# A change to a kernel

A Trainium2 kernel in raw Bass. Each change is traced through the code before it is run; then its result is given, and at the end why.

## The inputs

From the reference program:

~~~python
kernel_name = 'mk_cond_seq_d2_seqx_r4_797be2'
~~~

The reference program's inputs, by name, type and shape:

~~~text
x: float32 [8, 256, 256]
cond_256: float32 [8, 64]
fside_BxS_0: float32 [8, 256]
L0_cond_Wd: float32 [128, 256]
L0_cond_bd: float32 [128]
L0_cond_Wu: float32 [256, 128]
L0_cond_bu: float32 [256]
L0_cond_Wdd: float32 [32768, 64]
L0_cond_bdd: float32 [32768]
L0_cond_Wdu: float32 [32768, 64]
L0_cond_bdu: float32 [32768]
L1_cond_W_t1: float32 [256, 64]
L1_cond_b_t1: float32 [256]
L1_cond_W_t2: float32 [256, 256]
L1_cond_b_t2: float32 [256]
L1_cond_W_c: float32 [1536, 256]
L1_cond_b_c: float32 [1536]
L1_cond_W_qkv: float32 [768, 256]
L1_cond_b_qkv: float32 [768]
L1_cond_W_o: float32 [256, 256]
L1_cond_b_o: float32 [256]
L1_cond_W_f1: float32 [1024, 256]
L1_cond_b_f1: float32 [1024]
L1_cond_W_f2: float32 [256, 1024]
L1_cond_b_f2: float32 [256]
~~~

## The kernel

This version passes the check below. Parts that the changes do not touch are left out, as marked.

~~~python
import concourse.bass as bass
from concourse import mybir
from contextlib import ExitStack
FP32 = mybir.dt.float32
F32R = mybir.dt.float32r
ALU = mybir.AluOpType
ACT = mybir.ActivationFunctionType
AX = mybir.AxisListType
B = 8
P = 256
D = 256
BN = 128
HC = 64
NH, DH = 16, 16
F = 1024
KT = D // 128
TT = P // 128
FT = F // 128
EPS = 1e-5
DELTA_SCALE = 0.1
G, HALF, PP = 2, 2, 4
SET = G * HALF
STK = 3 * DH
MROW = 2 * STK
STACK_DMAS = HALF
STACK_PARTS = ((0, 1, 2), (0, 2, 1))
KH = 2
NCHUNK = 16
CHUNK = 2048
RING = 3
C_BD, C_BT1, C_BT2, C_EMB = 0, 1, 3, 5
C_BC = C_EMB + KT * B
C_BQKV = C_BC + 8 * B
C_BF1 = C_BQKV + 6 * B
C_END = C_BF1 + FT * B
T_G1, T_QB, T_KB, T_VB, T_G2, T_F1 = 0, 2, 4, 6, 8, 10
NPAR = 18
NPAR_A = 6
SM_STEPS = NH // 2 * TT
ST_STEPS = NH
SET_STEPS = ST_STEPS // SET
AHEAD = 2
S_BANKS = 3
B_Q, B_K, B_V = 1, 2, 0
M0, M1 = 3, 4
VAL = 5
X, Y = 6, 7
F1_BANKS = (Y, X, Y, X)
MAX_BANKS = (M0, M1)
MAX_BANKS_0 = (M0, M1, X, Y)
def build(nc, x_tok, x_feat, cols_in, hbd_in, ident_in, base_in, small_w, wc_in, wqkv_in, wf1_in, wdelta_in,
          wf2_in, wo_in, rows_in, bcrow_in, out):
    ctx = ExitStack()
    with ctx:
        def sb(name, shape, dt=FP32):
            return ctx.enter_context(nc.sbuf_tensor(name, shape, dt))
        def sem(name):
            return ctx.enter_context(nc.semaphore(name))
# ... lines 59 to 65 left out
        probs = [ring[:, i, :].rearrange("p (j t q) -> p j t q", j=PP, t=TT) for i in range(2)]
        gelu_f = ring[:, 0, :].rearrange("p (f n) -> p f n", f=FT)
        a2y, h2T_f = [ring[:, 2, i * 512:(i + 1) * 512].rearrange("p (k n) -> p k n", k=KT) for i in (2, 3)]
        x2 = [ring[:, 2, i * 512:(i + 1) * 512].rearrange("p (t n) -> p t n", t=TT) for i in range(2)]
        g_hi = sb("g_hi", [128, FT, P], F32R)
        g_lo = sb("g_lo", [128, FT, P], F32R)
        qk_parts = g_hi[:, :, :].rearrange("p (w h g) n -> p w h g n", w=2, h=2)
        arena = sb("arena", [128, 6656])
        wc = arena[:, 0:3072].rearrange("p (k n) -> p k n", k=KT)
# ... lines 75 to 79 left out
        def tile(at):
            return arena[:, at:at + 512].rearrange("p (t n) -> p t n", t=2)
# ... lines 82 to 127 left out
        PS = ctx.enter_context(nc.psum_tensor("PS", [128, 8, 512], FP32))
        def bank(n):
            return PS[:, n, :]
        qk_scr = nc.dram_tensor("qk_scr", (2, HALF * PP, 3, DH, G * P), FP32).ap()
        a_scr = nc.dram_tensor("a_scr", (B, 2 * D), FP32).ap()
        x1_scr = nc.dram_tensor("x1_scr", (B, P, D), FP32).ap()
        (ld_const, ld_small, ld_wc, ld_wqkv, ld_wf1, ld_x, ld_xT, ld_a12, stored, a_saved) = map(sem, (
            "ld_const", "ld_small", "ld_wc", "ld_wqkv", "ld_wf1", "ld_x", "ld_xT", "ld_a12", "stored", "a_saved"))
        (ld_rows, ld_x2, x1_saved, h1T_f_ready, h2T_f_ready) = map(sem, (
            "ld_rows", "ld_x2", "x1_saved", "h1T_f_ready", "h2T_f_ready"))
        ld_ring = [sem(f"ld_ring{i}") for i in range(RING)]
        (delta_done, delta_copied, deltaT_done, delta_ready) = map(sem, (
            "delta_done", "delta_copied", "deltaT_done", "delta_ready"))
        (pe_cond, act_cond, dve_cond, w_hi, w_lo, init_done, pool_init, ones_set) = map(sem, (
            "pe_cond", "act_cond", "dve_cond", "w_hi", "w_lo", "init_done", "pool_init",
            "ones_set"))
        (xb_ready, wd_ready, pa_ready, pt_ready, down_done, relu_ready, up_done, x1_ready, st1_ready, rs1_ready,
         h1_ready, h1tr_done, h1T_hi, h1T_lo, q_done, q_hi, q_lo, k_done, k_hi, k_lo, v_done, v_ready) = map(sem, (
            "xb_ready", "wd_ready", "pa_ready", "pt_ready", "down_done", "relu_ready", "up_done", "x1_ready",
            "st1_ready", "rs1_ready", "h1_ready", "h1tr_done", "h1T_hi", "h1T_lo", "q_done", "q_hi", "q_lo",
            "k_done", "k_hi", "k_lo", "v_done", "v_ready"))
        (q_saved, k_saved, q_stacked, k_stacked, sm_done, sm_read, mtr_done, negmaxT_ready, m_stacked, st_done,
         exp_done, pv_done, o_copied, otr_done, rden_ready, o_ready, ontr_done, oT_hi, oT_lo, wo_done) = map(sem, (
            "q_saved", "k_saved", "q_stacked", "k_stacked", "sm_done", "sm_read", "mtr_done", "negmaxT_ready",
            "m_stacked", "st_done", "exp_done", "pv_done", "o_copied", "otr_done", "rden_ready", "o_ready",
            "ontr_done", "oT_hi", "oT_lo", "wo_done"))
        (abias_ready, x2base_ready, a1o_ready, x2_ready, st2_ready, rs2_ready, h2_ready, x2b_ready, h2tr_done, h2T_hi,
         h2T_lo, f1_done, gelu_done, g_hi_done, g_lo_done, f2_done, a2y_ready, x3_ready, ve1_ready, ve2_ready,
         bns1_ready, bns2_ready) = map(sem, (
            "abias_ready", "x2base_ready", "a1o_ready", "x2_ready", "st2_ready", "rs2_ready", "h2_ready", "x2b_ready",
            "h2tr_done", "h2T_hi", "h2T_lo", "f1_done", "gelu_done", "g_hi_done", "g_lo_done", "f2_done",
            "a2y_ready", "x3_ready", "ve1_ready", "ve2_ready",
            "bns1_ready", "bns2_ready"))
        def nth(b, n, k):
            return b * n + k
        def real(b):
            return not isinstance(b, int) or 0 <= b < B
        def later(b, n=1):
            return not isinstance(b, int) or b >= n
        def one(b):
            return b.unsqueeze(1).to_broadcast([128, TT, D])
        block = ctx.enter_context(nc.Block())
        @block.sync
        def _(sp):
            def load_chunk(n):
                if n >= RING:
                    if n - RING < NCHUNK:
                        sp.wait_ge(delta_done, n - RING + 1)
                src = wdelta_in[n] if n < NCHUNK else (wf1_in, wf2_in, wo_in)[n - NCHUNK]
                sp.dma_start(ring[:, n % RING, 0:src.shape[1]], src).then_inc(ld_ring[n % RING], 16)
            def load_front(b, par_):
                if later(b):
                    sp.wait_ge(down_done, nth(b, 1, 0))
                sp.dma_start(xT, x_feat[bass.ds(b, 1)].rearrange("o (k p) n -> p (o k) n", p=128)).then_inc(ld_xT, 16)
                if later(b, 2):
                    sp.wait_ge(x1_saved, nth(b - 1, 16, 0))
                    sp.wait_ge(h1_ready, nth(b - 1, 1, 0))
                sp.dma_start(x_in[par_], x_tok[bass.ds(b, 1)].rearrange("o (t p) n -> p (o t) n", p=128))\
                  .then_inc(ld_x, 16)
            def save_x1(b, par_):
                sp.wait_ge(x1_ready, nth(b, 1, 1))
                sp.dma_start(x1_scr[bass.ds(b, 1)].rearrange("o (t p) n -> p (o t) n", p=128), x_in[par_])\
                  .then_inc(x1_saved, 16)
            def store(b, par_):
                sp.wait_ge(x3_ready, nth(b, 1, 1))
                sp.dma_start(out[bass.ds(b, 1)].rearrange("o (t p) n -> p (o t) n", p=128), x2[par_])\
                  .then_inc(stored, 16)
            def load_residual(b, par_):
# ... lines 196 to 199 left out
                if not real(b + 2):
                    sp.wait_ge(x1_saved, nth(b, 16, 16))
                sp.dma_start(x2[par_], x1_scr[bass.ds(b, 1)].rearrange("o (t p) n -> p (o t) n", p=128))\
                  .then_inc(ld_x2, 16)
                sp.dma_start(a12[par_].rearrange("p t n -> p (t n)"),
                             a_scr[bass.ds(b, 1), :].to_broadcast([128, 2 * D])).then_inc(ld_a12, 16)
            def save_qk(b, w, hi, lo, saved, stacked):
                if later(b):
                    sp.wait_ge(stacked, nth(b, STACK_DMAS * 16, 0))
                first, second, last = STACK_PARTS[w]
                sp.wait_ge(hi, nth(b, 1, 1))
                for part in (first, second):
                    sp.dma_start(qk_scr[w, :, part], qk_parts[:, w, 0].rearrange("p g n -> p (g n)").bitcast(FP32))\
                      .then_inc(saved, 16)
                sp.wait_ge(lo, nth(b, 1, 1))
                sp.dma_start(qk_scr[w, :, last], qk_parts[:, w, 1].rearrange("p g n -> p (g n)").bitcast(FP32))\
                  .then_inc(saved, 16)
            def stack(b, w, dst, saved, done):
                sp.wait_ge(saved, nth(b, 48, 48))
                for half in range(HALF):
                    at = half * STK
                    to = dst[at:at + STK, half] if w == 0 else dst[at:at + STK]
                    sp.dma_start(to.rearrange("r j g n -> r j (g n)").bitcast(FP32),
                                 qk_scr[w, half * PP:(half + 1) * PP].rearrange("j part d n -> (part d) j n"))\
                      .then_inc(done, 16)
            def phase1(i, par_):
                if real(i + 2):
                    load_front(i + 2, par_)
                if real(i + 1):
                    save_qk(i + 1, 0, q_hi, q_lo, q_saved, q_stacked)
                if real(i):
                    sp.wait_ge(negmaxT_ready, nth(i, 1, 1))
                    sp.dma_start(q_stack[par_][MROW:MROW + 1].rearrange("o a j g n -> o (a j g) n").bitcast(FP32),
                                 negmaxT[:, :].bitcast(FP32)).then_inc(m_stacked, 16)
                if real(i + 1):
                    save_qk(i + 1, 1, k_hi, k_lo, k_saved, k_stacked)
                    stack(i + 1, 0, q_stack[1 - par_], q_saved, q_stacked)
                    stack(i + 1, 1, k_stack[1 - par_], k_saved, k_stacked)
            def phase2(i, par_):
                if real(i - 2):
                    store(i - 2, par_)
                if real(i):
                    load_residual(i, par_)
                if real(i + 2):
                    save_x1(i + 2, par_)
            sp.dma_start(cols[:, :], cols_in).then_inc(ld_const, 16)
            sp.dma_start(hbd[:, :, :], hbd_in).then_inc(ld_const, 16)
# ... lines 247 to 266 left out
                load_chunk(n)
            sp.wait_ge(dve_cond, 3)
            sp.dma_start(a_scr, a_sb[:, :]).then_inc(a_saved, 16)
            save_x1(0, 0)
            save_qk(0, 0, q_hi, q_lo, q_saved, q_stacked)
            save_qk(0, 1, k_hi, k_lo, k_saved, k_stacked)
            sp.wait_ge(pool_init, 5)
            stack(0, 0, q_stack[0], q_saved, q_stacked)
            stack(0, 1, k_stack[0], k_saved, k_stacked)
            load_front(2, 0)
            save_x1(1, 1)
            save_qk(1, 0, q_hi, q_lo, q_saved, q_stacked)
            save_qk(1, 1, k_hi, k_lo, k_saved, k_stacked)
            stack(1, 0, q_stack[1], q_saved, q_stacked)
            stack(1, 1, k_stack[1], k_saved, k_stacked)
            sp.wait_ge(negmaxT_ready, 1)
            sp.dma_start(q_stack[0][MROW:MROW + 1].rearrange("o a j g n -> o (a j g) n").bitcast(FP32),
                         negmaxT[:, :].bitcast(FP32)).then_inc(m_stacked, 16)
            sp.wait_ge(a_saved, 16)
            sp.wait_ge(w_lo, 4)
# ... lines 287 to 298 left out
        def _(pool):
            def rstd(b, st_ready, mv, ve, ve_ready, rs, rs_ready):
# ... lines 301 to 303 left out
                pool.tensor_tensor(rs[:, :], ve[:, :], neghalf[:, :], ALU.pow).then_inc(rs_ready, 1)
            def biased(b, par_):
                pool.wait_ge(ld_x, nth(b, 16, 16))
                pool.tensor_tensor(x_in[par_], x_in[par_], one(rows[:, 0, :]), ALU.add).then_inc(xb_ready, 1)
            def rstd_front(b):
                rstd(b, st1_ready, mv1, ve1, ve1_ready, rs1, rs1_ready)
            def residual(b, par_):
                if later(b):
                    pool.wait_ge(x2b_ready, nth(b, 1, 0))
                pool.wait_ge(ld_a12, nth(b, 16, 16))
                pool.tensor_tensor(a1bo, a12[par_][:, 0, :], rows[:, 1, :], ALU.mult).then_inc(abias_ready, 1)
                pool.tensor_tensor(a2bf2, a12[par_][:, 1, :], rows[:, 2, :], ALU.mult).then_inc(abias_ready, 1)
                pool.wait_ge(ld_x2, nth(b, 16, 16))
                pool.wait_ge(abias_ready, nth(b, 2, 1))
                pool.tensor_tensor(x2[par_], x2[par_], one(a1bo), ALU.add).then_inc(x2base_ready, 1)
            def residual_end(b, par_):
                rstd(b, st2_ready, mv2, ve2, ve2_ready, rs2, rs2_ready)
                pool.wait_ge(h2_ready, nth(b, 1, 1))
                pool.wait_ge(abias_ready, nth(b, 2, 2))
                pool.tensor_tensor(x2[par_], x2[par_], one(a2bf2), ALU.add).then_inc(x2b_ready, 1)
            def mlp_end(c, par_):
                pool.wait_ge(a2y_ready, nth(c, 1, 1))
                pool.wait_ge(x2b_ready, nth(c, 1, 1))
                pool.tensor_tensor(x2[par_], x2[par_], a2y, ALU.add).then_inc(x3_ready, 1)
            def low(b, lo, whole, hi, ready, lo_ready):
                pool.wait_ge(ready, nth(b, 1, 1))
                pool.tensor_tensor(lo[:, :, :], whole, hi[:, :, :].bitcast(FP32), ALU.subtract).then_inc(lo_ready, 1)
            def phase1(i, par_):
                if real(i - 1):
                    residual(i - 1, 1 - par_)
                if real(i + 2):
                    biased(i + 2, par_)
                if real(i - 1):
                    residual_end(i - 1, 1 - par_)
                    low(i - 1, h2T[1], h2T_f, h2T[0], h2T_f_ready, h2T_lo)
            def phase2(i, par_):
                if real(i - 2):
                    mlp_end(i - 2, par_)
                if real(i + 2):
                    rstd_front(i + 2)
                    low(i + 2, h1T[1], h1T_f, h1T[0], h1T_f_ready, h1T_lo)
            pool.memset(neghalf[:, :], -0.5).then_inc(pool_init, 1)
            pool.memset(scrap[:, :], 0.0).then_inc(pool_init, 1)
            pool.memset(eps[:, :], EPS).then_inc(pool_init, 1)
            for i in range(2):
                pool.memset(q_stack[i][:, :, :, :, :].bitcast(FP32), 0.0).then_inc(pool_init, 1)
            pool.wait_ge(ld_rows, 16)
            pool.wait_ge(pool_init, 5)
            biased(0, 0)
            biased(1, 1)
            rstd_front(0)
            rstd_front(1)
            low(0, h1T[1], h1T_f, h1T[0], h1T_f_ready, h1T_lo)
            low(1, h1T[1], h1T_f, h1T[0], h1T_f_ready, h1T_lo)
            for n, w in enumerate((wf1, wf2, wo)):
                size = w[0].shape[1] * w[0].shape[2]
                pool.wait_ge(w_hi, 2 + n)
                pool.tensor_tensor(w[1][:, :, :].rearrange("p k n -> p (k n)"), ring[:, (NCHUNK + n) % RING, 0:size],
                                   w[0][:, :, :].rearrange("p k n -> p (k n)").bitcast(FP32), ALU.subtract)\
                    .then_inc(w_lo, 1)
            biased(2, 0)
            phase2(0, 0)
            phase1(1, 1)
            phase2(1, 1)
            with pool.Fori(2, B - 3, 2) as j:
                for u in range(2):
                    phase1(j + u, u)
                    phase2(j + u, u)
            for i in range(B - 2, B + 2):
                phase1(i, i % 2)
                phase2(i, i % 2)
        @block.scalar
        def _(act):
            def relu(b, at):
                act.wait_ge(down_done, nth(b, 1, 1))
                if isinstance(b, int) and b == 1:
                    act.wait_ge(up_done, 1)
                act.activation(downT, PS[:, at, 0:P], ACT.Relu, bias=cols[:, C_BD:C_BD + 1]).then_inc(relu_ready, 1)
# ... lines 382 to 386 left out
            def h1T_high(b, at):
                act.wait_ge(h1tr_done, nth(b, 1, 1))
                act.wait_ge(pa_ready, nth(b, 1, 1))
                tiles(h1T[0], at, ACT.Copy, lambda f: par_a[:, T_G1 + f:T_G1 + f + 1], scale=True).then_inc(h1T_hi, 1)
            def h1T_whole(b, at):
                tiles(h1T_f, at, ACT.Copy, lambda f: par_a[:, T_G1 + f:T_G1 + f + 1], scale=True)\
                    .then_inc(h1T_f_ready, 1)
            def h2T_high(b, par_):
                act.wait_ge(h2tr_done, nth(b, 1, 1))
                for out_, done in ((h2T[0], h2T_hi), (h2T_f, h2T_f_ready)):
                    tiles(out_, Y, ACT.Copy, lambda f: par_t[par_][:, T_G2 - NPAR_A + f:T_G2 - NPAR_A + f + 1],
                          scale=True).then_inc(done, 1)
            def q_high(b):
                act.wait_ge(q_done, nth(b, 1, 1))
                if later(b):
                    act.wait_ge(q_saved, nth(b, 48, 0))
                tiles(qk_parts[:, 0, 0], B_Q, ACT.Identity, lambda f: par_a[:, T_QB + f:T_QB + f + 1]).then_inc(q_hi, 1)
            def k_high(b):
                act.wait_ge(k_done, nth(b, 1, 1))
                if later(b):
                    act.wait_ge(k_saved, nth(b, 48, 0))
                tiles(qk_parts[:, 1, 0], B_K, ACT.Identity, lambda f: par_a[:, T_KB + f:T_KB + f + 1]).then_inc(k_hi, 1)
            def copy_v(b, par_):
                act.wait_ge(v_done, nth(b, 1, 1))
                for t in range(TT):
                    last = act.activation(v_aug[par_][:, t, :, 0:DH],
                                          PS[:, B_V, t * D:(t + 1) * D].rearrange("p (h n) -> p h n", n=DH), ACT.Copy)
                last.then_inc(v_ready, 1)
            def copy_negmax(i):
                act.wait_ge(mtr_done, nth(i, 1, 1))
                if later(i):
                    act.wait_ge(m_stacked, nth(i, 16, 0))
                act.activation(negmaxT[:, :], PS[0:NH, X, 0:P], ACT.Copy).then_inc(negmaxT_ready, 1)
            def copy_o(i, pair_):
                act.wait_ge(pv_done, nth(i, SET, 2 * pair_ + 2))
                act.activation(o_aug[:, 2 * pair_:2 * pair_ + 2, :].rearrange("p s n -> p (s n)"), bank(VAL), ACT.Copy)\
                   .then_inc(o_copied, 1)
            def table(func):
                act.activation(scrap[:, 1:2], scrap[:, 0:1], func)
            def phase1(i, par_):
                b, a, c = i + 1, i - 1, i - 2
                if real(b):
                    q_high(b)
                if real(a):
                    copy_o(a, 1)
                if real(i):
                    copy_negmax(i)
                if real(c):
                    table(ACT.Gelu_apprx_tanh)
                if real(b):
                    k_high(b)
                    copy_v(b, 1 - par_)
                if real(a):
                    act.wait_ge(ontr_done, nth(a, 1, 1))
                    act.wait_ge(pt_ready, nth(a, 1, 1))
                    tiles(oT[0], M0, ACT.Identity, lambda f: par_t[1 - par_][:, f:f + 1]).then_inc(oT_hi, 1)
                if real(c):
                    for m in range(4):
                        act.wait_ge(f1_done, nth(c, 4, m + 1))
                        for f in range(2):
                            col = T_F1 - NPAR_A + 2 * m + f
                            last = act.activation(gelu_f[:, 2 * m + f, :], PS[:, F1_BANKS[m], f * P:(f + 1) * P],
                                                  ACT.Gelu_apprx_tanh, bias=par_t[par_][:, col:col + 1])
                        last.then_inc(gelu_done, 1)
                    if real(i):
                        table(ACT.Exp)
                if real(a):
                    h2T_high(a, 1 - par_)
            def phase2(i, par_):
                a, c = i - 1, i - 2
                if not real(i):
                    return
                if real(c):
                    act.wait_ge(g_lo_done, nth(c, 4, 4))
                for n in range(ST_STEPS):
                    s, j = n // SET_STEPS, n % SET_STEPS
                    act.wait_ge(st_done, nth(i, ST_STEPS, n + 1))
                    if s >= 2 and j == 0:
                        act.wait_ge(pv_done, nth(i, SET, s - 1))
                    act.activation(probs[s % 2][:, j].rearrange("p t q -> p (t q)"), bank(n % S_BANKS), ACT.Exp,
                                   scale=DH ** -0.5).then_inc(exp_done, 1)
                    if n == 0 and real(i + 2):
                        relu(i + 2, X)
                    if n == 11:
                        copy_o(i, 0)
                    if n == 10 and real(i + 2):
                        h1T_high(i + 2, X)
                    if n == 11 and real(i + 2):
                        h1T_whole(i + 2, X)
            def copy_delta(n):
                act.wait_ge(delta_done, 2 * n + 2)
                if n >= 2:
                    act.wait_ge(deltaT_done, n - 1)
                act.activation(dtmp[:, n % 2, :], bank(n % 2), ACT.Copy).then_inc(delta_copied, 1)
            def weights_high(n, w):
                act.wait_ge(ld_ring[n % RING], 16 * (n // RING + 1))
                size = w[0].shape[1] * w[0].shape[2]
                act.activation(w[0][:, :, :].rearrange("p k n -> p (k n)"), ring[:, n % RING, 0:size], ACT.Copy)\
                   .then_inc(w_hi, 1)
            act.wait_ge(ld_const, 16 * 4)
# ... lines 487 to 495 left out
            act.wait_ge(ld_wqkv, 16)
            act.activation(wqkv[0][:, :, :], wqkv_f, ACT.Copy).then_inc(w_hi, 1)
            for n in range(2, NCHUNK // 2):
                copy_delta(n)
                if n == 5:
                    relu(0, X)
            relu(1, Y)
            h1T_high(0, X)
            h1T_whole(0, X)
            q_high(0)
            k_high(0)
            copy_v(0, 0)
            h1T_high(1, Y)
            h1T_whole(1, Y)
            weights_high(NCHUNK, wf1)
            q_high(1)
            k_high(1)
            copy_v(1, 1)
            weights_high(NCHUNK + 1, wf2)
            weights_high(NCHUNK + 2, wo)
            copy_negmax(0)
            act.wait_ge(pool_init, 5)
            act.wait_ge(w_lo, 4)
            phase2(0, 0)
            phase1(1, 1)
            phase2(1, 1)
            with act.Fori(2, B - 3, 2) as j:
                for u in range(2):
# ... lines 524 to 529 left out
        def _(dve):
            def cut(lo, x, hi):
                return dve.tensor_tensor(lo, x, hi.bitcast(FP32), ALU.subtract)
            def stats(b, x, ready, bn, bn_ready, mv, st_ready):
                dve.wait_ge(ready, nth(b, 1, 1))
                for t in range(TT):
                    last = dve.bn_stats(bn[:, t, :], x[:, t, :])
                last.then_inc(bn_ready, 1)
                dve.wait_ge(init_done, 1)
                dve.wait_ge(bn_ready, nth(b, 1, 1))
                for t in range(TT):
                    last = dve.bn_aggr(mv[:, t, :], bn[:, t, :])
                last.then_inc(st_ready, 1)
            def normalise(b, h, x, mv, rs, rs_ready, h_ready):
                dve.wait_ge(rs_ready, nth(b, 1, 1))
                for t in range(TT):
                    last = dve.tensor_scalar(h[:, t, :], x[:, t, :], mv[:, t, 0:1], rs[:, t:t + 1],
                                             ALU.subtract, ALU.mult)
                last.then_inc(h_ready, 1)
            def low_part(b, hi_ready, lo_ready, lo, hi, at, column, op):
                dve.wait_ge(hi_ready, nth(b, 1, 1))
                for f in range(KT):
                    last = dve.scalar_tensor_tensor(lo[:, f, :], PS[:, at, f * P:(f + 1) * P], column(f),
                                                    hi[:, f, :].bitcast(FP32), op, ALU.subtract)
                last.then_inc(lo_ready, 1)
            def adapter_down(b):
                if later(b):
                    dve.wait_ge(down_done, nth(b, 1, 0))
                dve.tensor_copy(wd_cur, w_ad[:, bass.ds(b, 1), 0:D].rearrange("p o (k n) -> p (o k) n", k=KT))\
                   .then_inc(wd_ready, 1)
            def parameters_a(b):
                if later(b):
                    dve.wait_ge(k_hi, nth(b, 1, 0))
                    dve.wait_ge(k_lo, nth(b, 1, 0))
                dve.tensor_copy(par_a[:, :], par[:, bass.ds(b, 1), 0:NPAR_A].rearrange("p o n -> p (o n)"))\
                   .then_inc(pa_ready, 1)
            def x1_sum(b, par_, at):
                dve.wait_ge(up_done, nth(b, 1, 1))
                dve.wait_ge(xb_ready, nth(b, 1, 1))
                dve.tensor_tensor(x_in[par_], bank(at).rearrange("p (t n) -> p t n", t=TT), x_in[par_], ALU.add)\
                   .then_inc(x1_ready, 1)
            def stats1(b, par_):
                stats(b, x_in[par_], x1_ready, bn1, bns1_ready, mv1, st1_ready)
            def norm1(b, par_):
                if later(b):
                    dve.wait_ge(h1tr_done, nth(b, 1, 0))
                normalise(b, h1, x_in[par_], mv1, rs1, rs1_ready, h1_ready)
            def q_low(b):
                low_part(b, q_hi, q_lo, qk_parts[:, 0, 1], qk_parts[:, 0, 0], B_Q,
                         lambda f: par_a[:, T_QB + f:T_QB + f + 1], ALU.add)
            def k_low(b):
                low_part(b, k_hi, k_lo, qk_parts[:, 1, 1], qk_parts[:, 1, 0], B_K,
                         lambda f: par_a[:, T_KB + f:T_KB + f + 1], ALU.add)
            def o_divided(a, par_):
                dve.wait_ge(otr_done, nth(a, 1, 1))
                o4 = PS[:, M0:M0 + 2, :].rearrange("p t (h n) -> p t h n", n=32)
                dve.reciprocal(rden[:, :, :], o4[:, :, :, DH]).then_inc(rden_ready, 1)
                dve.wait_ge(rden_ready, nth(a, 1, 1))
                for t in range(TT):
                    last = dve.tensor_tensor(o_tok[:, t, :].rearrange("p (h n) -> p h n", n=DH), o4[:, t, :, 0:DH],
                                             rden[:, t, :].unsqueeze(2).to_broadcast([128, NH, DH]), ALU.mult)
                last.then_inc(o_ready, 1)
            def residual(a, par_):
                dve.wait_ge(wo_done, nth(a, 1, 1))
                dve.wait_ge(x2base_ready, nth(a, 1, 1))
                dve.tensor_tensor(h2, bank(M1).rearrange("p (t n) -> p t n", t=TT), one(a12[par_][:, 0, :]), ALU.mult)\
                   .then_inc(a1o_ready, 1)
                dve.wait_ge(a1o_ready, nth(a, 1, 1))
                dve.tensor_tensor(x2[par_], x2[par_], h2, ALU.add).then_inc(x2_ready, 1)
            def gelu_cut(c, m):
                dve.wait_ge(gelu_done, nth(c, 4, m + 1))
                two = slice(2 * m, 2 * m + 2)
                dve.tensor_copy(g_hi[:, two, :], gelu_f[:, two, :]).then_inc(g_hi_done, 1)
                dve.wait_ge(g_hi_done, nth(c, 4, m + 1))
                cut(g_lo[:, two, :], gelu_f[:, two, :], g_hi[:, two, :]).then_inc(g_lo_done, 1)
            def mlp_end(c, par_):
                dve.wait_ge(f2_done, nth(c, 1, 1))
                if later(c):
                    dve.wait_ge(x3_ready, nth(c, 1, 0))
                dve.tensor_tensor(a2y, bank(VAL).rearrange("p (t n) -> p t n", t=TT), one(a12[par_][:, 1, :]), ALU.mult)\
                   .then_inc(a2y_ready, 1)
            def phase1(i, par_):
                b, a, c = i + 1, i - 1, i - 2
                if real(b):
                    q_low(b)
                if real(a):
                    if later(a, 2):
                        dve.wait_ge(gelu_done, nth(a - 1, 4, 0))
                    dve.tensor_copy(par_t[1 - par_][:, :], par[:, bass.ds(a, 1), NPAR_A:NPAR].rearrange("p o n -> p (o n)"))\
                       .then_inc(pt_ready, 1)
                if real(a):
                    o_divided(a, 1 - par_)
                if real(b):
                    k_low(b)
                if real(a):
                    low_part(a, oT_hi, oT_lo, oT[1], oT[0], M0, lambda f: par_t[1 - par_][:, f:f + 1], ALU.add)
                if real(c):
                    if real(b):
                        dve.wait_ge(q_saved, nth(b, 48, 48))
                    gelu_cut(c, 0)
                if real(a):
                    residual(a, 1 - par_)
                if real(c):
                    gelu_cut(c, 1)
                if real(a):
                    stats(a, x2[1 - par_], x2_ready, bn2, bns2_ready, mv2, st2_ready)
                if real(c):
                    if real(b):
                        dve.wait_ge(k_saved, nth(b, 48, 48))
                    gelu_cut(c, 2)
                if real(a):
                    normalise(a, h2, x2[1 - par_], mv2, rs2, rs2_ready, h2_ready)
                if real(c):
                    gelu_cut(c, 3)
                if real(i + 2):
                    adapter_down(i + 2)
                    parameters_a(i + 2)
                if real(b):
                    for n in range(AHEAD):
                        row_max(b, n)
            def row_max(b, n, banks=MAX_BANKS):
                s, t, j = n // 4, n // 2 % 2, 2 * (n % 2)
                g, half = s // HALF, s % HALF
                at = half * PP * G + j * G + g
                dve.wait_ge(sm_done, nth(b, SM_STEPS, n + 1))
                dve.tensor_reduce(negmax[:, t, at:at + G + 1:G], bank(banks[n % len(banks)]).rearrange("p (j n) -> p j n", j=2),
                                  AX.X, ALU.max, negate=True).then_inc(sm_read, 1)
            def phase2(i, par_):
                a, c = i - 1, i - 2
                if real(c):
                    mlp_end(c, par_)
                for n in range(AHEAD, SM_STEPS):
                    if real(i + 1):
                        row_max(i + 1, n)
                    if real(i + 2):
                        if n == 6:
                            x1_sum(i + 2, par_, X)
                        if n == 7:
                            stats1(i + 2, par_)
                        if n == 9:
                            norm1(i + 2, par_)
            for i in range(2):
                dve.memset(k_stack[i][MROW:MROW + 1].bitcast(FP32), 1.0).then_inc(ones_set, 1)
            dve.wait_ge(ld_const, 16 * 4)
            dve.wait_ge(pe_cond, 2)
            for f in range(KT):
                last = dve.scalar_tensor_tensor(z2[:, f, :], PS[:, VAL, f * B:(f + 1) * B], cols[:, C_BT2 + f:C_BT2 + f + 1],
                                                cols[:, C_EMB + f * B:C_EMB + (f + 1) * B], ALU.add, ALU.add)
            last.then_inc(dve_cond, 1)
            def add_delta(n):
# ... lines 680 to 714 left out
            dve.wait_ge(delta_ready, 4)
            adapter_down(0)
            for n in range(4, NCHUNK // 2):
                add_delta(n)
                if n == 6:
                    adapter_down(1)
            x1_sum(0, 0, X)
            stats1(0, 0)
            norm1(0, 0)
            x1_sum(1, 1, Y)
            stats1(1, 1)
            norm1(1, 1)
            q_low(0)
            k_low(0)
            parameters_a(1)
            q_low(1)
            k_low(1)
            dve.wait_ge(pe_cond, 6)
            dve.tensor_tensor(par[:, :, T_F1:T_F1 + FT].rearrange("p b c -> p c b"),
                              PS[:, VAL, 0:FT * B].rearrange("p (c b) -> p c b", b=B),
                              cols[:, C_BF1:C_BF1 + FT * B].rearrange("p (c b) -> p c b", b=B), ALU.add).then_inc(dve_cond, 1)
            for n in range(SM_STEPS):
                row_max(0, n, MAX_BANKS_0)
            adapter_down(2)
            parameters_a(2)
            dve.wait_ge(dve_cond, 5)
            for n in range(AHEAD):
                row_max(1, n)
            phase2(0, 0)
            phase1(1, 1)
            phase2(1, 1)
            with dve.Fori(2, B - 3, 2) as j:
                for u in range(2):
# ... lines 748 to 753 left out
        def _(pe):
            def three(out, terms, first=True, last=True, **kw):
                n = len(terms)
                for i, (lhs, rhs) in enumerate(terms):
                    for a, c in ((0, 0), (0, 1), (1, 0)):
                        m = pe.matmul(out, lhs[a], rhs[c], start=first and i == 0 and a == c == 0,
                                      stop=last and i == n - 1 and a == 1, **kw)
                return m
            def pair(x, *at):
                return [p[at] for p in x]
            full = slice(None)
            def down(b, at):
                pe.wait_ge(ld_xT, nth(b, 16, 16))
                pe.wait_ge(wd_ready, nth(b, 1, 1))
                for k in range(KT):
                    m = pe.matmul(PS[:, at, 0:P], wd_cur[:, k, :], xT[:, k, :], start=k == 0, stop=k == KT - 1)
                m.then_inc(down_done, 1)
            def up(b, at):
                pe.wait_ge(relu_ready, nth(b, 1, 1))
                for t in range(TT):
                    m = pe.matmul(PS[:, at, t * D:(t + 1) * D], downT[:, t * 128:(t + 1) * 128],
                                  w_ad[:, bass.ds(b, 1), D:2 * D].rearrange("p o n -> p (o n)"), start=True, stop=True)
                m.then_inc(up_done, 1)
# ... lines 777 to 782 left out
            def h1_transpose(b, at):
                pe.wait_ge(h1_ready, nth(b, 1, 1))
                transpose4(bank(at), h1).then_inc(h1tr_done, 1)
            def h2_transpose(a):
                pe.wait_ge(h2_ready, nth(a, 1, 1))
                transpose4(bank(Y), h2).then_inc(h2tr_done, 1)
            def project_tile(w, at, g):
                c = slice((w * G + g) * 128, (w * G + g + 1) * 128)
                return three(PS[:, at, g * P:(g + 1) * P],
                             [(pair(wqkv, full, k, c), pair(h1T, full, k, full)) for k in range(KT)])
            def project_q():
                project_tile(0, B_Q, 0)
                project_tile(0, B_Q, 1).then_inc(q_done, 1)
            def project_k(between=None):
                project_tile(1, B_K, 0)
                if between is not None:
                    o_transpose(between)
                project_tile(1, B_K, 1).then_inc(k_done, 1)
            def project_v():
                for t in range(TT):
                    c = slice(t * 128, (t + 1) * 128)
                    m = three(PS[:, B_V, t * D:(t + 1) * D],
                              [(pair(h1T, full, k, c), pair(wqkv, full, k, slice(2 * D, 3 * D))) for k in range(KT)])
                m.then_inc(v_done, 1)
            def negmax_transpose(i):
                pe.wait_ge(sm_read, nth(i, SM_STEPS, SM_STEPS))
                for t in range(TT):
                    m = pe.transpose(PS[0:NH, X, t * 128:(t + 1) * 128], negmax[:, t, :], ident[:, :])
                m.then_inc(mtr_done, 1)
            def o_transpose(a):
                pe.wait_ge(o_copied, nth(a, 2, 2))
                for t in range(TT):
                    for s in range(SET):
                        m = pe.transpose(PS[:, M0 + t, s * 128:(s + 1) * 128], o_aug[:, s, t * 128:(t + 1) * 128],
                                         ident[:, :])
                m.then_inc(otr_done, 1)
            def o_back(a):
                pe.wait_ge(o_ready, nth(a, 1, 1))
                transpose4(bank(M0), o_tok).then_inc(ontr_done, 1)
# ... lines 822 to 829 left out
            def mlp_in(c, m4):
                if m4 == 0:
                    pe.wait_ge(h2T_hi, nth(c, 1, 1))
                    pe.wait_ge(h2T_lo, nth(c, 1, 1))
                elif m4 >= 2:
                    pe.wait_ge(gelu_done, nth(c, 4, m4 - 1))
                for f in range(2):
                    col = slice((2 * m4 + f) * 128, (2 * m4 + f + 1) * 128)
                    m = three(PS[:, F1_BANKS[m4], f * P:(f + 1) * P],
                              [(pair(wf1, full, k, col), pair(h2T, full, k, full)) for k in range(KT)])
                m.then_inc(f1_done, 1)
# ... lines 841 to 855 left out
            def max_step(b, par_, n, banks=MAX_BANKS):
                s, t, j = n // 4, n // 2 % 2, 2 * (n % 2)
                g, half = s // HALF, s % HALF
                if n == 0:
                    pe.wait_ge(q_stacked, nth(b, STACK_DMAS * 16, STACK_DMAS * 16))
                    pe.wait_ge(k_stacked, nth(b, STACK_DMAS * 16, STACK_DMAS * 16))
                if n == 1 and later(b, 2):
                    pe.wait_ge(a1o_ready, nth(b - 2, 1, 1))
                if n >= len(banks):
                    pe.wait_ge(sm_read, nth(b, SM_STEPS, n - len(banks) + 1))
                for p in range(2):
                    m = pe.matmul(PS[:, banks[n % len(banks)], p * P:(p + 1) * P],
                                  q_stack[par_][0:MROW, half, j + p, g, t * 128:(t + 1) * 128],
                                  k_stack[par_][0:MROW, j + p, g, :], start=True, stop=True)
                m.then_inc(sm_done, 1)
            def score_step(b, par_, n):
                s, j = n // SET_STEPS, n % SET_STEPS
                g, half = s // HALF, s % HALF
                if n >= S_BANKS:
                    pe.wait_ge(exp_done, nth(b, ST_STEPS, n - S_BANKS + 1))
                for t in range(TT):
                    m = pe.matmul(PS[:, n % S_BANKS, t * P:(t + 1) * P],
                                  k_stack[par_][0:MROW + 1, j, g, t * 128:(t + 1) * 128],
                                  q_stack[par_][0:MROW + 1, half, j, g, :], start=True, stop=True)
                m.then_inc(st_done, 1)
# ... lines 881 to 891 left out
            def phase1(i, par_):
                b, a, c = i + 1, i - 1, i - 2
                if real(b):
                    pe.wait_ge(h1T_hi, nth(b, 1, 1))
                    pe.wait_ge(h1T_lo, nth(b, 1, 1))
                    pe.wait_ge(exp_done, nth(a, ST_STEPS, ST_STEPS - 2))
                    project_q()
                if real(a):
                    values(a, 1 - par_, SET - 1, 0)
                    values(a, 1 - par_, SET - 1, 1)
                if real(i):
                    negmax_transpose(i)
                if real(b):
                    project_k(between=a)
                    project_v()
                elif real(a):
                    o_transpose(a)
                if real(a):
                    o_back(a)
                if real(c):
                    mlp_in(c, 0)
                if real(c):
                    if real(i):
                        pe.wait_ge(negmaxT_ready, nth(i, 1, 1))
                    mlp_in(c, 1)
                if real(a):
                    project_o(a)
                if real(c):
                    mlp_in(c, 2)
                    mlp_in(c, 3)
                    mlp_out(c, a, b, par_)
                else:
                    if real(a):
                        h2_transpose(a)
                    if real(b):
                        for n in range(AHEAD):
                            max_step(b, 1 - par_, n)
            def phase2(i, par_):
                a, c = i - 1, i - 2
                if not real(i):
                    if real(a):
                        pe.wait_ge(a2y_ready, nth(c, 1, 1))
                    return
                if real(i + 1):
                    pe.wait_ge(q_lo, nth(i + 1, 1, 1))
                    pe.wait_ge(k_lo, nth(i + 1, 1, 1))
                    pe.wait_ge(v_ready, nth(i + 1, 1, 1))
                pe.wait_ge(m_stacked, nth(i, 16, 16))
                for n in range(ST_STEPS):
                    score_step(i, par_, n)
                    if real(i + 1) and n + AHEAD < SM_STEPS:
                        max_step(i + 1, 1 - par_, n + AHEAD)
                    if n == 0 and real(i + 2):
                        down(i + 2, X)
                    if n == 3 and real(i + 2):
                        up(i + 2, X)
                    if n == 9 and real(i + 2):
                        h1_transpose(i + 2, X)
                    s, t = (n - 5) // SET_STEPS, (n - 5) % SET_STEPS / 2
                    if n >= 5 and t in (0, 1):
                        if n == 5 and real(c):
                            pe.wait_ge(a2y_ready, nth(c, 1, 1))
                        values(i, par_, s, int(t))
            def delta_chunk(n):
                b2, half = n // 2, n % 2
                pe.wait_ge(ld_ring[n % RING], 16 * (n // RING + 1))
                if half == 0 and b2 >= 2:
                    pe.wait_ge(delta_copied, b2 - 1)
                data = ring[:, n % RING, :].rearrange("p (k j n) -> p k j n", k=KH, j=2)
# ... lines 961 to 1004 left out
            for n in range(3, NCHUNK // 2):
# ... lines 1006 to 1008 left out
                if n == 5:
                    down(0, X)
            delta_transpose(NCHUNK // 2 - 1)
            down(1, Y)
            pe.wait_ge(delta_ready, NCHUNK // 2)
            up(0, X)
            up(1, Y)
            h1_transpose(0, X)
            pe.wait_ge(h1T_hi, 1)
# ... lines 1018 to 1025 left out
            columns(VAL, 8, wf1_f, mod[:, 6:8, :]).then_inc(pe_cond, 1)
            pe.wait_ge(h1T_hi, 2)
            pe.wait_ge(h1T_lo, 2)
            pe.wait_ge(q_lo, 1)
            pe.wait_ge(k_lo, 1)
            pe.wait_ge(v_ready, 1)
            project_q()
            project_k()
            project_v()
            for n in range(SM_STEPS):
                max_step(0, 0, n, MAX_BANKS_0)
            negmax_transpose(0)
            pe.wait_ge(ones_set, 2)
            pe.wait_ge(dve_cond, 5)
            for n in range(AHEAD):
                max_step(1, 1, n)
            phase2(0, 0)
            pe.wait_ge(w_lo, 4)
            phase1(1, 1)
            phase2(1, 1)
            with pe.Fori(2, B - 3, 2) as j:
# ... lines 1047 to 1052 left out
def kernel(x, cond_256, fside_BxS_0, L0_cond_Wd, L0_cond_bd, L0_cond_Wu, L0_cond_bu, L0_cond_Wdd, L0_cond_bdd,
# ... lines 1054 to 1065 left out
    def by_tile(w):
        return w.reshape(-1, 128, w.shape[1]).transpose(1, 0, 2)
    def column(v, repeat=1):
        return np.repeat(v.reshape(-1, 128).T, repeat, axis=1)
# ... lines 1070 to 1078 left out
    def down_columns(w):
        return w.reshape(BN, KT, 128, -1).transpose(2, 1, 0, 3).reshape(128, 2 * 128, -1)
    def up_columns(w):
        return w.reshape(D, BN, -1).transpose(1, 0, 2)
# ... lines 1083 to 1096 left out
    args = {k: nc.dram_tensor(k, v.shape, mybir.dt.from_np(v.dtype), kind="ExternalInput").ap()
            for k, v in arrays.items()}
    args["out"] = nc.dram_tensor("out", (B, P, D), FP32, kind="ExternalOutput").ap()
# ... lines 1100 to 1103 left out
~~~

## The check

Each version is built for the chip and then run in the instruction-level simulator with its race detector on. The run must end, and the outputs must be finite and agree with the reference within bounds. A version can fail by a data race, a semaphore race, a deadlock, NaN or inf, wrong values, a read of memory that it has not written, or a refusal by the build. The simulator fills memory that was never written with NaN and refuses most reads of bytes that still belong to an earlier tile.

## Change 1, to the kernel above

~~~diff
--- before.py
+++ after.py
@@ -42,6 +42,7 @@
 AHEAD = 2
 S_BANKS = 3
 B_Q, B_K, B_V = 1, 2, 0
+B_F = B_Q
 M0, M1 = 3, 4
 VAL = 5
 X, Y = 6, 7
@@ -180,8 +181,8 @@
                     sp.wait_ge(down_done, nth(b, 1, 0))
                 sp.dma_start(xT, x_feat[bass.ds(b, 1)].rearrange("o (k p) n -> p (o k) n", p=128)).then_inc(ld_xT, 16)
                 if later(b, 2):
-                    sp.wait_ge(x1_saved, nth(b - 1, 16, 0))
-                    sp.wait_ge(h1_ready, nth(b - 1, 1, 0))
+                    sp.wait_ge(x1_saved, nth(b, 16, 0))
+                    sp.wait_ge(h1_ready, nth(b, 1, 0))
                 sp.dma_start(x_in[par_], x_tok[bass.ds(b, 1)].rearrange("o (t p) n -> p (o t) n", p=128))\
                   .then_inc(ld_x, 16)
             def save_x1(b, par_):
@@ -273,8 +274,8 @@
             sp.wait_ge(pool_init, 5)
             stack(0, 0, q_stack[0], q_saved, q_stacked)
             stack(0, 1, k_stack[0], k_saved, k_stacked)
+            save_x1(1, 1)
             load_front(2, 0)
-            save_x1(1, 1)
             save_qk(1, 0, q_hi, q_lo, q_saved, q_stacked)
             save_qk(1, 1, k_hi, k_lo, k_saved, k_stacked)
             stack(1, 0, q_stack[1], q_saved, q_stacked)
@@ -329,10 +330,12 @@
                 pool.wait_ge(ready, nth(b, 1, 1))
                 pool.tensor_tensor(lo[:, :, :], whole, hi[:, :, :].bitcast(FP32), ALU.subtract).then_inc(lo_ready, 1)
             def phase1(i, par_):
+                if real(i + 2):
+                    biased(i + 2, par_)
                 if real(i - 1):
                     residual(i - 1, 1 - par_)
                 if real(i + 2):
-                    biased(i + 2, par_)
+                    rstd_front(i + 2)
                 if real(i - 1):
                     residual_end(i - 1, 1 - par_)
                     low(i - 1, h2T[1], h2T_f, h2T[0], h2T_f_ready, h2T_lo)
@@ -340,7 +343,6 @@
                 if real(i - 2):
                     mlp_end(i - 2, par_)
                 if real(i + 2):
-                    rstd_front(i + 2)
                     low(i + 2, h1T[1], h1T_f, h1T[0], h1T_f_ready, h1T_lo)
             pool.memset(neghalf[:, :], -0.5).then_inc(pool_init, 1)
             pool.memset(scrap[:, :], 0.0).then_inc(pool_init, 1)
@@ -362,6 +364,7 @@
                                    w[0][:, :, :].rearrange("p k n -> p (k n)").bitcast(FP32), ALU.subtract)\
                     .then_inc(w_lo, 1)
             biased(2, 0)
+            rstd_front(2)
             phase2(0, 0)
             phase1(1, 1)
             phase2(1, 1)
@@ -436,6 +439,8 @@
                 if real(b):
                     k_high(b)
                     copy_v(b, 1 - par_)
+                if real(i + 2):
+                    relu(i + 2, B_F)
                 if real(a):
                     act.wait_ge(ontr_done, nth(a, 1, 1))
                     act.wait_ge(pt_ready, nth(a, 1, 1))
@@ -448,6 +453,13 @@
                             last = act.activation(gelu_f[:, 2 * m + f, :], PS[:, F1_BANKS[m], f * P:(f + 1) * P],
                                                   ACT.Gelu_apprx_tanh, bias=par_t[par_][:, col:col + 1])
                         last.then_inc(gelu_done, 1)
+                        two = slice(2 * m, 2 * m + 2)
+                        if m == 0 and real(b):
+                            act.wait_ge(q_saved, nth(b, 48, 48))
+                        if m == 2 and real(b):
+                            act.wait_ge(k_saved, nth(b, 48, 48))
+                        act.wait_ge(gelu_done, nth(c, 4, m + 1))
+                        act.activation(g_hi[:, two, :], gelu_f[:, two, :], ACT.Copy).then_inc(g_hi_done, 1)
                     if real(i):
                         table(ACT.Exp)
                 if real(a):
@@ -465,13 +477,11 @@
                         act.wait_ge(pv_done, nth(i, SET, s - 1))
                     act.activation(probs[s % 2][:, j].rearrange("p t q -> p (t q)"), bank(n % S_BANKS), ACT.Exp,
                                    scale=DH ** -0.5).then_inc(exp_done, 1)
-                    if n == 0 and real(i + 2):
-                        relu(i + 2, X)
                     if n == 11:
                         copy_o(i, 0)
-                    if n == 10 and real(i + 2):
+                    if n == 2 and real(i + 2):
                         h1T_high(i + 2, X)
-                    if n == 11 and real(i + 2):
+                    if n == 5 and real(i + 2):
                         h1T_whole(i + 2, X)
             def copy_delta(n):
                 act.wait_ge(delta_done, 2 * n + 2)
@@ -511,6 +521,7 @@
             q_high(1)
             k_high(1)
             copy_v(1, 1)
+            relu(2, B_F)
             weights_high(NCHUNK + 1, wf2)
             weights_high(NCHUNK + 2, wo)
             copy_negmax(0)
@@ -597,9 +608,7 @@
                 dve.wait_ge(a1o_ready, nth(a, 1, 1))
                 dve.tensor_tensor(x2[par_], x2[par_], h2, ALU.add).then_inc(x2_ready, 1)
             def gelu_cut(c, m):
-                dve.wait_ge(gelu_done, nth(c, 4, m + 1))
                 two = slice(2 * m, 2 * m + 2)
-                dve.tensor_copy(g_hi[:, two, :], gelu_f[:, two, :]).then_inc(g_hi_done, 1)
                 dve.wait_ge(g_hi_done, nth(c, 4, m + 1))
                 cut(g_lo[:, two, :], gelu_f[:, two, :], g_hi[:, two, :]).then_inc(g_lo_done, 1)
             def mlp_end(c, par_):
@@ -610,6 +619,8 @@
                    .then_inc(a2y_ready, 1)
             def phase1(i, par_):
                 b, a, c = i + 1, i - 1, i - 2
+                if real(i + 2):
+                    adapter_down(i + 2)
                 if real(b):
                     q_low(b)
                 if real(a):
@@ -617,32 +628,32 @@
                         dve.wait_ge(gelu_done, nth(a - 1, 4, 0))
                     dve.tensor_copy(par_t[1 - par_][:, :], par[:, bass.ds(a, 1), NPAR_A:NPAR].rearrange("p o n -> p (o n)"))\
                        .then_inc(pt_ready, 1)
-                if real(a):
                     o_divided(a, 1 - par_)
                 if real(b):
                     k_low(b)
                 if real(a):
                     low_part(a, oT_hi, oT_lo, oT[1], oT[0], M0, lambda f: par_t[1 - par_][:, f:f + 1], ALU.add)
+                if real(i + 2):
+                    x1_sum(i + 2, par_, B_F)
                 if real(c):
-                    if real(b):
-                        dve.wait_ge(q_saved, nth(b, 48, 48))
                     gelu_cut(c, 0)
+                if real(i + 2):
+                    stats1(i + 2, par_)
                 if real(a):
                     residual(a, 1 - par_)
                 if real(c):
                     gelu_cut(c, 1)
+                if real(i + 2):
+                    norm1(i + 2, par_)
                 if real(a):
                     stats(a, x2[1 - par_], x2_ready, bn2, bns2_ready, mv2, st2_ready)
                 if real(c):
-                    if real(b):
-                        dve.wait_ge(k_saved, nth(b, 48, 48))
                     gelu_cut(c, 2)
                 if real(a):
                     normalise(a, h2, x2[1 - par_], mv2, rs2, rs2_ready, h2_ready)
                 if real(c):
                     gelu_cut(c, 3)
                 if real(i + 2):
-                    adapter_down(i + 2)
                     parameters_a(i + 2)
                 if real(b):
                     for n in range(AHEAD):
@@ -661,13 +672,6 @@
                 for n in range(AHEAD, SM_STEPS):
                     if real(i + 1):
                         row_max(i + 1, n)
-                    if real(i + 2):
-                        if n == 6:
-                            x1_sum(i + 2, par_, X)
-                        if n == 7:
-                            stats1(i + 2, par_)
-                        if n == 9:
-                            norm1(i + 2, par_)
             for i in range(2):
                 dve.memset(k_stack[i][MROW:MROW + 1].bitcast(FP32), 1.0).then_inc(ones_set, 1)
             dve.wait_ge(ld_const, 16 * 4)
@@ -733,9 +737,15 @@
             dve.tensor_tensor(par[:, :, T_F1:T_F1 + FT].rearrange("p b c -> p c b"),
                               PS[:, VAL, 0:FT * B].rearrange("p (c b) -> p c b", b=B),
                               cols[:, C_BF1:C_BF1 + FT * B].rearrange("p (c b) -> p c b", b=B), ALU.add).then_inc(dve_cond, 1)
+            adapter_down(2)
             for n in range(SM_STEPS):
                 row_max(0, n, MAX_BANKS_0)
-            adapter_down(2)
+                if n == 5:
+                    x1_sum(2, 0, B_F)
+                if n == 6:
+                    stats1(2, 0)
+                if n == 8:
+                    norm1(2, 0)
             parameters_a(2)
             dve.wait_ge(dve_cond, 5)
             for n in range(AHEAD):
@@ -906,10 +916,15 @@
                     project_v()
                 elif real(a):
                     o_transpose(a)
+                if real(i + 2):
+                    pe.wait_ge(q_lo, nth(b, 1, 1))
+                    down(i + 2, B_F)
                 if real(a):
                     o_back(a)
                 if real(c):
                     mlp_in(c, 0)
+                if real(i + 2):
+                    up(i + 2, B_F)
                 if real(c):
                     if real(i):
                         pe.wait_ge(negmaxT_ready, nth(i, 1, 1))
@@ -936,16 +951,14 @@
                     pe.wait_ge(q_lo, nth(i + 1, 1, 1))
                     pe.wait_ge(k_lo, nth(i + 1, 1, 1))
                     pe.wait_ge(v_ready, nth(i + 1, 1, 1))
+                if real(i + 2):
+                    pe.wait_ge(x1_ready, nth(i + 2, 1, 1))
                 pe.wait_ge(m_stacked, nth(i, 16, 16))
                 for n in range(ST_STEPS):
                     score_step(i, par_, n)
                     if real(i + 1) and n + AHEAD < SM_STEPS:
                         max_step(i + 1, 1 - par_, n + AHEAD)
-                    if n == 0 and real(i + 2):
-                        down(i + 2, X)
-                    if n == 3 and real(i + 2):
-                        up(i + 2, X)
-                    if n == 9 and real(i + 2):
+                    if n == 1 and real(i + 2):
                         h1_transpose(i + 2, X)
                     s, t = (n - 5) // SET_STEPS, (n - 5) % SET_STEPS / 2
                     if n >= 5 and t in (0, 1):
@@ -1032,8 +1045,12 @@
             project_q()
             project_k()
             project_v()
+            pe.wait_ge(q_lo, 2)
+            down(2, B_F)
             for n in range(SM_STEPS):
                 max_step(0, 0, n, MAX_BANKS_0)
+                if n == 1:
+                    up(2, B_F)
             negmax_transpose(0)
             pe.wait_ge(ones_set, 2)
             pe.wait_ge(dve_cond, 5)
~~~

### Trace

1. Hunks in order.
- `B_F = B_Q`: names PSUM bank 1.
- `load_front`: the x1_saved and h1_ready thresholds move from b-1 to b.
- SP prologue: `save_x1(1, 1)` moves ahead of `load_front(2, 0)`.
- Pool: `biased` goes first in phase1, `rstd_front(i + 2)` moves from phase2 to phase1, and the prologue gains `rstd_front(2)`.
- Act: `relu` moves to phase1 on bank 1. The g_hi copy comes over from DVE with the q_saved and k_saved waits. h1T copies move to n==2 and n==5. `relu(2, B_F)` joins the prologue.
- DVE: `gelu_cut` loses its copy and the gelu_done wait. `adapter_down` goes first; x1_sum, stats1 and norm1 move to phase1, and for batch 2 to the prologue.
- PE: `down` and `up` move to phase1 on bank 1, phase2 gains an x1_ready wait, h1_transpose moves to n==1, and the prologue gains down(2) and up(2).

2. load_front thresholds. For b=2 the wait is x1_saved >= 32 and h1_ready >= 2. Saves 0 and 1 are both issued earlier on SP, so 32 is exactly everything issued. norm1(1,1) precedes q_low(0) on DVE, and SP has already passed save_qk(0), which needs q_lo. For b=3, in phase1(1), the wait is 48; save_x1(2) belongs to phase2(0). For b=7, in phase1(5), it is 112, and save 6 belongs to phase2(4).
Could a later save supply the increments? save_x1(b) is issued only in phase2(b-2), after this wait. By the Trainium skill's DMA page, intermediate counts do not prove that data landed; here every threshold is the full issued total. The tail wait `nth(b, 16, 16)` for b=6 is 112, already proven before save 7 was issued. For b=7 it is 128, the total. No ambiguity.

3. x_in reuse. The DMA into x_in[par_] for b overwrites batch b-2. Its save is covered by x1_saved, and its last DVE reader, norm1(b-2), by h1_ready >= b. load_residual(i) reads x1_scr of batch i. In phase1(i), load_front(i+2) has proven saves 0..i+1, so that read is ordered.

4. Bank 1 in phase1(i): project_q(b), then q_high on Act, then q_low on DVE, which waits for q_hi. PE then executes `pe.wait_ge(q_lo, nth(b, 1, 1))` and `down(i + 2, B_F)`. Both readers of the projection are finished. relu waits down_done; `up` waits relu_ready, so Act has left the bank before PE rewrites it. x1_sum waits up_done.
The next writer of bank 1 is score_step n=1 in phase2(i), behind `pe.wait_ge(x1_ready, nth(i + 2, 1, 1))`. With i+2=8 there is no adapter, and the existing q_lo wait covers the bank. After that, project_q in phase1(i+1) waits for exp_done up to step 13, the last step on bank 1 (13 % 3 = 1). No collision.

5. downT, wd_cur and xT. relu(b) has no up_done wait for b>=2. PE issues up(b-1) before down(b), and the skill's TensorE page says that matmuls start and complete in program order. down_done(b) therefore implies that up(b-1) has read downT. adapter_down(b) and the xT load both wait for down_done >= b. These hold.

6. Is there a cycle in phase1(1) (b=2, a=0, c absent, batch 3)? DVE: adapter_down(3) needs down_done 3, met in the prologue; q_low(2) follows q_hi. PE: project_q, values, negmax_transpose(1), project_k with o_transpose(0), project_v, then down(3) with q_lo 3, wd_ready 4 and ld_xT 64. Act reaches relu(3) after copy_v(2), needing from PE only work before down(3). PE continues to o_back(0), which needs o_divided, itself ahead of x1_sum on DVE; then up(3) needs relu. Act's ontr_done wait follows o_back. DVE x1_sum needs up_done 4 and xb_ready 4; Pool runs biased(3) first. rstd_front(3) on Pool waits for stats1(3), and nothing between on DVE needs Pool beyond x2base_ready(0), which Pool has already posted in residual(0).

7. Middle trip i=4, c=2, a=3, b=5, batch 6. PE: down(6), o_back(3), mlp_in(2,0), up(6). mlp_in needs h2T of batch 2 from the previous trip. Act: relu(6), oT, then gelu m=0. q_saved >= 288 comes from SP save_qk(5,0), which needs q_hi and q_lo 6, both past. Then g_hi_done 9 releases gelu_cut(2,0). DVE takes x1_sum(6) first, released by up(6) without gelu. norm1(6) needs rs1_ready 7, which Pool posts after stats1(6). residual(3) needs wo_done; project_o follows mlp_in(2,1) on PE and needs no norm1. At m=2 Act waits k_saved 288: SP needs negmaxT_ready 5 and k_lo 6, both from earlier instructions. No cycle.

8. Removed waits in gelu_cut. The gelu_done wait and both saved waits leave DVE. g_hi as qk_parts splits its 8 tiles into w=0 (tiles 0..3, q) and w=1 (tiles 4..7, k). Act writes tiles 0,1 at m=0 after q_saved and 4,5 at m=2 after k_saved; m=1 and m=3 inherit. `act.wait_ge(gelu_done, nth(c, 4, m + 1))` guards the read of gelu_f on the same engine. DVE's cut waits g_hi_done, which follows the gelu. g_lo reuse is ordered because f1_done(c) follows mlp_out of c-1 on PE. ACT.Copy into F32R already appears in weights_high, so the operand is accepted. The skill lists copy in every table set, so Copy between Gelus is legal.

9. Bank X for h1_transpose at n==1. Its former occupants in phase1 are negmaxT (read by Act, proven through m_stacked), mlp_in 1 (read by gelu m=1) and mlp_in 3 (read by gelu m=3). The h1_ready wait alone does not prove gelu m=3, because norm1 stands before gelu_cut 2. mlp_out's waits are left out. The removed `down(i + 2, X)` wrote the same bank even earlier, at n==0, behind that same mlp_out; in addition score_step 3 comes after this point, so exp_done does not close it either. mlp_out consumes all g_lo tiles, each produced after its gelu, which would close it; its lines are unseen, and the change does not touch them. X's next writer is negmax_transpose(i+1), behind h1T_hi and h1T_lo of i+2, which prove both Act reads.

10. h1T at n==2 and n==5. Act's h1T_high waits h1tr_done(i+2), after project_v(i+1) on PE, so h1T is free. h1T_f was read by Pool's low(i+1), whose h1T_lo PE awaited before project_q. pa_ready(i+2) comes from parameters_a in phase1. exp at n==2 needs only score steps 0..2, and PE's transpose precedes step 2: no deadlock.

11. Prologue. DVE adapter_down(2) needs down_done 2. PE waits q_lo 2, then down(2). Act's relu(2) precedes weights_high for wf2 and wo; Pool's biased(2) needs w_hi 4, downstream of relu, not upstream. PE: max_step 0, 1, then up(2). DVE: row_max 0..5, then x1_sum(2) waits xb_ready 3. PE may stall on sm_read, but Pool and Act advance independently. rstd_front(2) gets stats1(2) at n==6, and norm1(2) at n==8 needs h1tr_done 2, from hidden PE lines; q_lo(1) already depends on batch 1's transpose. phase2(0) then awaits x1_ready 3.

12. Aliases among h1, downT, xT, wd_cur and the o_tok or h2 tiles are in lines left out. Moving the adapter beside attention output work would matter only if they shared bytes; nothing printed shows it.

13. No fault follows from the printed lines. The riskiest new access is the bank 1 reuse by down and up, closed by the q_lo wait before `down` and the x1_ready wait before the score steps. The unseen arena layout is the residual doubt. The forecast is a pass.

Verdict before the run: it passes the check (chance of passing: 77 in 100).

### Result

The version passed the check.

## Why change 1 passed

A near version failed with a semaphore race:

~~~text
SemaphoreRace: SP (I-159) waits for semaphore $112 x1_saved >= 32, which can be met by SP (I-129) (incremented it to 32) and also by SP (I-155) (incremented it to 48): on hardware the wait may pass after either.
~~~

From that version to this one:

~~~diff
--- before.py
+++ after.py
@@ -182,6 +182,6 @@
                 sp.dma_start(xT, x_feat[bass.ds(b, 1)].rearrange("o (k p) n -> p (o k) n", p=128)).then_inc(ld_xT, 16)
                 if later(b, 2):
-                    sp.wait_ge(x1_saved, nth(b - 1, 16, 0))
-                    sp.wait_ge(h1_ready, nth(b - 1, 1, 0))
+                    sp.wait_ge(x1_saved, nth(b, 16, 0))
+                    sp.wait_ge(h1_ready, nth(b, 1, 0))
                 sp.dma_start(x_in[par_], x_tok[bass.ds(b, 1)].rearrange("o (t p) n -> p (o t) n", p=128))\
                   .then_inc(ld_x, 16)
@@ -275,6 +275,6 @@
             stack(0, 0, q_stack[0], q_saved, q_stacked)
             stack(0, 1, k_stack[0], k_saved, k_stacked)
+            save_x1(1, 1)
             load_front(2, 0)
-            save_x1(1, 1)
             save_qk(1, 0, q_hi, q_lo, q_saved, q_stacked)
             save_qk(1, 1, k_hi, k_lo, k_saved, k_stacked)
~~~

The weak point is `sp.wait_ge(x1_saved, nth(b, 16, 0))` in `load_front`, because each `save_x1` adds 16 to one semaphore.

In the near version the threshold was `nth(b - 1, 16, 0)`. A threshold of 32 belongs to b=3, called from `phase1(1, 1)`; SP's own calls are left out, but the other four engines print `phase2(0, 0)` before it. By then SP has issued saves 0, 1 and 2, the last in `phase2(0, 0)`. The message fits: I-129, reaching 32, is likely save 1, and I-155, reaching 48, is likely save 2. SP waits for 32 with 48 issued.

The rule comes from the message and agrees with the Trainium skill's DMA page: early engine increments of a later DMA can fill the count, so a count below the total issued proves that an earlier DMA landed only when each increment beyond it is ordered after those that the wait counts.

With `nth(b, 16, 0)`, b=3 waits for 48 after three saves, and b=7 waits for 112 after seven. For b=2 the wait is 32, so `save_x1(1, 1)` must now stand before `load_front(2, 0)`; in the old order SP would wait for a save that it had not yet issued (not run).

The passing kernel also had the `b - 1` threshold and the old order. What protected it there is not worked out here.

On a chip. No chip run of this version is shown, and a pass in the simulator leaves that open.

The trace in hindsight. Step 2 decided the case: it recounted the thresholds as 32 for b=2, 48 for b=3 and 112 for b=7, each equal to all saves issued so far, which is what the near version lacked. Steps 4, 6, 7 and 11 closed the bank 1 reuse and the possible cycles mostly with printed waits; step 11, for one, took batch 1's transpose from left-out PE lines. Step 9 rested on the left-out `mlp_out` lines and step 12 on the left-out arena layout; the run reported no fault at either, which settles them for the simulator only.

To carry over. When a DMA queue issues several transfers that add to one semaphore, check at each wait that the threshold equals the total of all increments issued so far, or that each increment beyond the threshold is ordered after the wait or after the increments that it counts, as for the tail wait of 112 in step 2. If a threshold is raised, check that the transfer supplying the added count is issued before the wait.
